# Vector-engine ordering in the FFN weight-quantisation phase (`_p45_quant`)

A Trainium2 kernel in raw Bass for eight cores, reviewed for correctness before it was run.

## The reference

~~~python
import numpy as np
import jax
import jax.numpy as jnp
def _softmax(x, axis=-1):
    return jax.nn.softmax(x, axis=axis)
def _gelu(x):
    return jax.nn.gelu(x, approximate=True)
def _silu(x):
    return jax.nn.silu(x)
def _sigmoid(x):
    return jax.nn.sigmoid(x)
def _layernorm(x, axis=-1, eps=1e-5):
    m = jnp.mean(x, axis=axis, keepdims=True)
    v = jnp.var(x, axis=axis, keepdims=True)
    return (x - m) / jnp.sqrt(v + eps)
def _scatter_add(tgt, idx, src, axis=0):
    return tgt.at[idx].add(src)
def _segment_sum(src, seg, n):
    return jax.ops.segment_sum(src, seg, n)
kernel_name = 'mk_sandwich_d1_jaxref_1024_c514d4'
def setup_inputs(seed: int = 0):
    np.random.seed(seed)
    _w = jnp.asarray
    def _L0_attn_setup():
        import jax, jax.numpy as jnp
        import numpy as np
        EMBED = 1024
        N_HEAD = 16
        HEAD_DIM = EMBED // N_HEAD
        key = jax.random.key(seed)
        ks = jax.random.split(key, 9)
        def xavier(k, shape, fan_in, fan_out):
            bound = float(np.sqrt(6.0 / (fan_in + fan_out)))
            return jax.random.uniform(k, shape, jnp.float32, -bound, bound)
        x = jax.random.normal(ks[0], (4, 2048, EMBED), jnp.float32)
        wq = xavier(ks[1], (N_HEAD, EMBED, HEAD_DIM), EMBED, HEAD_DIM)
        wk = xavier(ks[2], (N_HEAD, EMBED, HEAD_DIM), EMBED, HEAD_DIM)
        wv = xavier(ks[3], (N_HEAD, EMBED, HEAD_DIM), EMBED, HEAD_DIM)
        bq = jnp.zeros((N_HEAD, 1, HEAD_DIM), jnp.float32)
        bk = jnp.zeros((N_HEAD, 1, HEAD_DIM), jnp.float32)
        bv = jnp.zeros((N_HEAD, 1, HEAD_DIM), jnp.float32)
        bnd = 1.0 / float(np.sqrt(EMBED))
        wo = jax.random.uniform(ks[4], (EMBED, EMBED), jnp.float32, -bnd, bnd)
        bo = jax.random.uniform(ks[5], (EMBED,), jnp.float32, -bnd, bnd)
        return {'x': x, 'wq': wq, 'bq': bq, 'wk': wk, 'bk': bk, 'wv': wv, 'bv': bv, 'wo': wo, 'bo': bo}
    _L0_attn_in = _L0_attn_setup()
    def _L0_ffn_setup():
        import jax, jax.numpy as jnp
        import numpy as np
        B, S, D_MODEL, D_HIDDEN = (4, 2048, 1024, 4096)
        def act_quant(x):
            scale = 127.0 / jnp.clip(jnp.max(jnp.abs(x), axis=-1, keepdims=True), 1e-05)
            return jnp.clip(jnp.round(x * scale), -128, 127) / scale
        def weight_quant(w):
            scale = 1.0 / jnp.clip(jnp.mean(jnp.abs(w)), 1e-05)
            return jnp.clip(jnp.round(w * scale), -1, 1) / scale
        def bit_linear(x, w):
            xq = x + jax.lax.stop_gradient(act_quant(x) - x)
            wq = w + jax.lax.stop_gradient(weight_quant(w) - w)
            return jnp.einsum('bsd,hd->bsh', xq, wq)
        def depthwise_conv1d(x_bcl, w, b):
            y = jax.lax.conv_general_dilated(x_bcl, w, window_strides=(1,), padding=[(1, 1)], dimension_numbers=('NCH', 'OIH', 'NCH'), feature_group_count=x_bcl.shape[1])
            return y + b[None, :, None]
        key = jax.random.key(seed)
        ks = jax.random.split(key, 5)
        lim1 = 1.0 / np.sqrt(D_MODEL)
        lim2 = 1.0 / np.sqrt(D_HIDDEN)
        limc = 1.0 / np.sqrt(3.0)
        return {'x': jax.random.normal(ks[0], (B, S, D_MODEL), dtype=jnp.float32), 'w1': jax.random.uniform(ks[1], (D_HIDDEN, D_MODEL), jnp.float32, -lim1, lim1), 'conv_w': jax.random.uniform(ks[2], (D_HIDDEN, 1, 3), jnp.float32, -limc, limc), 'conv_b': jax.random.uniform(ks[3], (D_HIDDEN,), jnp.float32, -limc, limc), 'w2': jax.random.uniform(ks[4], (D_MODEL, D_HIDDEN), jnp.float32, -lim2, lim2)}
    _L0_ffn_in = _L0_ffn_setup()
    _d = {
        "L0_attn_x": _L0_attn_in["x"],
        "L0_attn_wq": _L0_attn_in["wq"],
        "L0_attn_bq": _L0_attn_in["bq"],
        "L0_attn_wk": _L0_attn_in["wk"],
        "L0_attn_bk": _L0_attn_in["bk"],
        "L0_attn_wv": _L0_attn_in["wv"],
        "L0_attn_bv": _L0_attn_in["bv"],
        "L0_attn_wo": _L0_attn_in["wo"],
        "L0_attn_bo": _L0_attn_in["bo"],
        "L0_ffn_w1": _L0_ffn_in["w1"],
        "L0_ffn_conv_w": _L0_ffn_in["conv_w"],
        "L0_ffn_conv_b": _L0_ffn_in["conv_b"],
        "L0_ffn_w2": _L0_ffn_in["w2"],
    }
    _x0 = _d["L0_attn_x"]
    _d["L0_attn_x"] = jax.random.normal(jax.random.fold_in(jax.random.key(seed), 1), (16, 2048, 1024), dtype=_x0.dtype)
    del _x0
    return _d
def reference(L0_attn_x, L0_attn_wq, L0_attn_bq, L0_attn_wk, L0_attn_bk, L0_attn_wv, L0_attn_bv, L0_attn_wo, L0_attn_bo, L0_ffn_w1, L0_ffn_conv_w, L0_ffn_conv_b, L0_ffn_w2):
    def _L0_attn_ref(x, wq, bq, wk, bk, wv, bv, wo, bo):
        import jax, jax.numpy as jnp
        import numpy as np
        EMBED = 1024
        N_HEAD = 16
        HEAD_DIM = EMBED // N_HEAD
        q = jnp.einsum('bsd,hde->bhse', x, wq) + bq
        k = jnp.einsum('bsd,hde->bhse', x, wk) + bk
        v = jnp.einsum('bsd,hde->bhse', x, wv) + bv
        scale = 1.0 / jnp.sqrt(jnp.asarray(q.shape[-1], q.dtype))
        scores = jax.nn.softmax(jnp.einsum('bhse,bhte->bhst', q, k) * scale, axis=-1)
        att = jnp.einsum('bhst,bhte->bhse', scores, v)
        b, h, s, e = att.shape
        att = att.transpose(0, 2, 1, 3).reshape(b, s, h * e)
        return att @ wo.T + bo
    def _L0_ffn_ref(x, w1, conv_w, conv_b, w2):
        import jax, jax.numpy as jnp
        import numpy as np
        B, S, D_MODEL, D_HIDDEN = (4, 2048, 1024, 4096)
        def act_quant(x):
            scale = 127.0 / jnp.clip(jnp.max(jnp.abs(x), axis=-1, keepdims=True), 1e-05)
            return jnp.clip(jnp.round(x * scale), -128, 127) / scale
        def weight_quant(w):
            scale = 1.0 / jnp.clip(jnp.mean(jnp.abs(w)), 1e-05)
            return jnp.clip(jnp.round(w * scale), -1, 1) / scale
        def bit_linear(x, w):
            xq = x + jax.lax.stop_gradient(act_quant(x) - x)
            wq = w + jax.lax.stop_gradient(weight_quant(w) - w)
            return jnp.einsum('bsd,hd->bsh', xq, wq)
        def depthwise_conv1d(x_bcl, w, b):
            y = jax.lax.conv_general_dilated(x_bcl, w, window_strides=(1,), padding=[(1, 1)], dimension_numbers=('NCH', 'OIH', 'NCH'), feature_group_count=x_bcl.shape[1])
            return y + b[None, :, None]
        h = bit_linear(x, w1)
        h = depthwise_conv1d(h.transpose(0, 2, 1), conv_w, conv_b)
        h = h.transpose(0, 2, 1)
        h = jax.nn.silu(h)
        return bit_linear(h, w2)
    x = L0_attn_x
    x = x + _layernorm(_L0_attn_ref(_layernorm(x, axis=-1), L0_attn_wq, L0_attn_bq, L0_attn_wk, L0_attn_bk, L0_attn_wv, L0_attn_bv, L0_attn_wo, L0_attn_bo), axis=-1)
    x = x + _layernorm(_L0_ffn_ref(_layernorm(x, axis=-1), L0_ffn_w1, L0_ffn_conv_w, L0_ffn_conv_b, L0_ffn_w2), axis=-1)
    return x
~~~

## The kernel before

This version failed with a data race:

~~~text
RaceCondition: Single-core race (core 0)
WRITE(c1b) without proper synchronization with prior op READ(c1b) which is DVE instruction #791, but this WRITE is only synchronized with DVE instructions through #790.
Prior Instruction I-8514 : DVE TensorScalarPtr out=[dt.bfloat16@s0_w1q_set:[[32768, 128], [1, 2048]]] in=[dt.bfloat16@c1b_set:[[2048, 128], [1, 2048]], -1, dt.bfloat16@c2b_set:[[2048, 128], [1, 2048]]] op0=AluOpType.add reverse0=False op1=AluOpType.add reverse1=False apply_transpose=False is_tensor_scalar_addr=False is_scalar_tensor_tensor=True is_tensor_tensor_scan=False negate_second_output=False  update:S[p45_vector_done]++1
Current Instruction I-8516 : DVE TensorScalarPtr out=[dt.bfloat16@c1b_set:[[2048, 128], [1, 2048]]] in=[dt.float32@wst_set+2048:[[4096, 128], [1, 2048]], dt.float32@swcol_sb_set:[[2, 128], [1, 1]], 0.5] op0=AluOpType.mult reverse0=False op1=AluOpType.is_ge reverse1=False apply_transpose=False is_tensor_scalar_addr=False is_scalar_tensor_tensor=False is_tensor_tensor_scan=False negate_second_output=False  update:S[p45_vector_done]++1
~~~

Parts that the change does not touch are left out, as marked.

~~~python
import numpy as np
import ml_dtypes
import concourse.bass as bass
import concourse.mybir as mybir
from concourse.bass_utils import run_bass_kernel_spmd
F32 = mybir.dt.float32
BF16 = mybir.dt.bfloat16
I32 = mybir.dt.int32
AF = mybir.ActivationFunctionType
ALU = mybir.AluOpType
AX = mybir.AxisListType
NCORES = 8
SEQS = 2
S = 2048
D = 1024
H = 16
E = 64
DH = 4096
NT = S // 128
DC = D // 128
HC = DH // 128
VW = H * (E + 1)
Q = 1024
_CACHE = {}
# ... lines 25 to 31 left out
def build_nc():
# ... lines 33 to 35 left out
    dr["x"] = nc.dram_tensor("x", [SEQS, S, D], F32, kind="ExternalInput")
    for n, shp in [("wq_t", [D, D]), ("wk_t", [D, D]), ("wv_t", [D, D]),
# ... lines 38 to 42 left out
        dr[n] = nc.dram_tensor(n, shp, F32, kind="ExternalInput")
    dr["eye16"] = nc.dram_tensor("eye16", [128, 128], BF16, kind="ExternalInput")
    dr["out"] = nc.dram_tensor("out", [SEQS, S, D], F32, kind="ExternalOutput")
    dr["x2scr"] = nc.dram_tensor("x2scr", [SEQS, S, D], F32, kind="Internal")
    dr["fscr"] = nc.dram_tensor("fscr", [S, D], F32, kind="Internal")
    dr["w1qscr"] = nc.dram_tensor("w1qscr", [128, DC * DH], BF16, kind="Internal")
    dr["w2qscr"] = nc.dram_tensor("w2qscr", [128, HC * D], BF16, kind="Internal")
    for n, shp, dt in [("ones32", [128, 128], F32), ("eye16", [128, 128], BF16),
# ... lines 51 to 59 left out
        sb[n] = nc.alloc_sbuf_tensor(n + "_sb", shp, dt)
# ... lines 61 to 65 left out
def _p0(ctx):
    nc, dr, sb = ctx.nc, ctx.dr, ctx.sb
    cst = nc.alloc_semaphore("p0_const_loaded")
    bias = nc.alloc_semaphore("p0_bias_loaded")
    w_in = [nc.alloc_semaphore("p0_w_in0"), nc.alloc_semaphore("p0_w_in1")]
    ones = nc.alloc_semaphore("p0_ones_set")
    vd = nc.alloc_semaphore("p0_vector_done")
    pe = nc.alloc_semaphore("p0_matmul_done")
    chunks = [("w1_t", c * 128, DH, 0) for c in range(DC)] + \
             [("w2_t", c * 128, D, 1) for c in range(HC)]
    with (
        nc.sbuf_tensor("p0st", [128, 2 * DH], F32) as p0st,
        nc.psum_tensor("p0ps", [128, 8], F32) as p0ps,
# ... lines 79 to 132 left out
def _seq(ctx, s):
    nc = ctx.nc
    with (
        nc.sbuf_tensor(f"s{s}_xqfm", [128, DC * S], BF16) as xqfm,
        nc.sbuf_tensor(f"s{s}_ivfm", [128, S], F32) as ivfm,
    ):
        with nc.sbuf_tensor(f"s{s}_big32", [128, DC * S], BF16) as big32:
            with (
                nc.sbuf_tensor(f"s{s}_qpk", [128, DC * S], BF16) as qpk,
                nc.sbuf_tensor(f"s{s}_kpk", [128, DC * S], BF16) as kpk,
                nc.sbuf_tensor(f"s{s}_vsb", [128, NT * VW], BF16) as vsb,
# ... lines 144 to 149 left out
        with (
            nc.sbuf_tensor(f"s{s}_w1q", [128, DC * DH], BF16) as w1q,
            nc.sbuf_tensor(f"s{s}_w2q", [128, HC * D], BF16) as w2q,
# ... lines 153 to 159 left out
def _p1_ln1(ctx, s, xn1):
    nc, dr, sb = ctx.nc, ctx.dr, ctx.sb
    x_in = [nc.alloc_semaphore(f"s{s}p1_x_in0"), nc.alloc_semaphore(f"s{s}p1_x_in1")]
    vd = nc.alloc_semaphore(f"s{s}p1_vector_done")
    sd = nc.alloc_semaphore(f"s{s}p1_sqrt_done")
    tr = nc.alloc_semaphore(f"s{s}p1_transposed")
    st6, st2, sdc = sb["st6"], sb["st2"], sb["sdc"]
    with (
        nc.sbuf_tensor(f"s{s}_xint", [128, 2 * D], F32) as xint,
        nc.sbuf_tensor(f"s{s}_xn1t", [128, D], BF16) as xn1t,
        nc.psum_tensor(f"s{s}_p1ps", [128, D], BF16) as p1ps,
# ... lines 171 to 213 left out
def _p2_qk(ctx, s, xn1, qpk, kpk, wt):
    nc, dr, sb = ctx.nc, ctx.dr, ctx.sb
    w_in = [nc.alloc_semaphore(f"s{s}p2_wq_in"), nc.alloc_semaphore(f"s{s}p2_wk_in")]
    mm = nc.alloc_semaphore(f"s{s}p2_matmul_done")
    ev = nc.alloc_semaphore(f"s{s}p2_evacuated")
    wv_in = nc.alloc_semaphore(f"s{s}p2_wv_in")
    with (
        nc.psum_tensor(f"s{s}_qps0", [128, S], F32) as qps0,
        nc.psum_tensor(f"s{s}_qps1", [128, S], F32) as qps1,
# ... lines 223 to 265 left out
def _p2_v(ctx, s, xn1, vsb, wt):
    nc, sb = ctx.nc, ctx.sb
    mm = nc.alloc_semaphore(f"s{s}p2v_matmul_done")
    ev = nc.alloc_semaphore(f"s{s}p2v_evacuated")
    v4 = vsb[:].rearrange("p (kt h e) -> p kt h e", kt=NT, h=H)
    with (
        nc.psum_tensor(f"s{s}_vps0", [128, D], F32) as vps0,
        nc.psum_tensor(f"s{s}_vps1", [128, D], F32) as vps1,
# ... lines 274 to 301 left out
def _p3_attn(ctx, s, qpk, kpk, vsb, attn, ivr):
    nc, sb = ctx.nc, ctx.sb
    init = nc.alloc_semaphore(f"s{s}p3_rows_set")
    qa_in = nc.alloc_semaphore(f"s{s}p3_q_odd_in")
    ka_in = nc.alloc_semaphore(f"s{s}p3_k_odd_in")
    odd_out = nc.alloc_semaphore(f"s{s}p3_odd_moved")
    vd = nc.alloc_semaphore(f"s{s}p3_vector_done")
    mx = nc.alloc_semaphore(f"s{s}p3_bound_done")
    sc = nc.alloc_semaphore(f"s{s}p3_scores_done")
    av = nc.alloc_semaphore(f"s{s}p3_attv_done")
    bc = nc.alloc_semaphore(f"s{s}p3_inverse_spread")
    ex = nc.alloc_semaphore(f"s{s}p3_exp_done")
# ... lines 314 to 343 left out
    with (
        nc.sbuf_tensor(f"s{s}_pt", [128, 3 * S], BF16) as pt,
        nc.sbuf_tensor(f"s{s}_oddh", [64, S], BF16) as oddh,
        nc.sbuf_tensor(f"s{s}_qa", [65, 2 * S], BF16) as qa,
        nc.sbuf_tensor(f"s{s}_ka", [65, 2 * S], BF16) as ka,
        nc.sbuf_tensor(f"s{s}_mke", [64, 65], BF16) as mke,
        nc.psum_tensor(f"s{s}_sc0", [128, Q], F32) as sc0,
        nc.psum_tensor(f"s{s}_sc1", [128, Q], F32) as sc1,
        nc.psum_tensor(f"s{s}_atps", [65, S], F32) as atps,
# ... lines 353 to 507 left out
                        scores(h, kt, j)
                attv(h, 0, 0)
                attv(h, 0, 1)
                for kt in range(3, NT):
                    if kt == 7 and h >= 1:
                        spread(h - 1)
                    for j in range(2):
                        scores(h, kt, j)
                        attv(h, kt - 2, j)
                for j in range(2):
                    attv(h, NT - 2, j)
                    attv(h, NT - 1, j)
            spread(H - 1)
def _p4_proj_ln(ctx, s, attn, xqfm, ivfm):
    nc, dr, sb = ctx.nc, ctx.dr, ctx.sb
    wo_in = nc.alloc_semaphore(f"s{s}p4_wo_in")
    x_in = [nc.alloc_semaphore(f"s{s}p4_x_in0"), nc.alloc_semaphore(f"s{s}p4_x_in1")]
    x2_out = [nc.alloc_semaphore(f"s{s}p4_x2_out0"), nc.alloc_semaphore(f"s{s}p4_x2_out1")]
    mm = nc.alloc_semaphore(f"s{s}p4_proj_done")
    tr = nc.alloc_semaphore(f"s{s}p4_transposed")
    rw = nc.alloc_semaphore(f"s{s}p4_scale_row")
    vd = nc.alloc_semaphore(f"s{s}p4_vector_done")
    sd = nc.alloc_semaphore(f"s{s}p4_sqrt_done")
    st6, st2, sdc, ivrow = sb["st6"], sb["st2"], sb["sdc"], sb["ivrow"]
    NV = 26
    with (
        nc.sbuf_tensor(f"s{s}_wo", [128, DC * D], BF16) as wo,
        nc.sbuf_tensor(f"s{s}_xint2", [128, 2 * D], F32) as xint2,
        nc.sbuf_tensor(f"s{s}_ao", [128, D], F32) as ao,
        nc.sbuf_tensor(f"s{s}_x2t", [128, 2 * D], F32) as x2t,
        nc.sbuf_tensor(f"s{s}_xn2", [128, D], F32) as xn2,
        nc.sbuf_tensor(f"s{s}_yq", [128, D], F32) as yq,
        nc.sbuf_tensor(f"s{s}_qi32", [128, D], I32) as qi32,
        nc.sbuf_tensor(f"s{s}_r0f", [128, D], F32) as r0f,
        nc.sbuf_tensor(f"s{s}_dbf", [128, D], F32) as dbf,
        nc.sbuf_tensor(f"s{s}_f1f", [128, D], F32) as f1f,
        nc.sbuf_tensor(f"s{s}_xqt", [128, D], BF16) as xqt,
        nc.psum_tensor(f"s{s}_op0", [128, D], F32) as op0,
        nc.psum_tensor(f"s{s}_op1", [128, D], F32) as op1,
        nc.psum_tensor(f"s{s}_trp", [128, D], BF16) as trp,
        nc.psum_tensor(f"s{s}_ivt", [1, 128], F32) as ivt,
        nc.psum_tensor(f"s{s}_ivb", [128, 128], F32) as ivb,
        nc.Block() as blk,
    ):
        ops = (op0, op1)
        def half(t, i):
            return t[:, (i % 2) * D:(i % 2) * D + D]
        @blk.gpsimd
        def _(g):
            g.dma_start(wo[:].rearrange("p (c d) -> p c d", c=DC),
                        dr["wo_t"][:].rearrange("(c p) d -> p c d", p=128)).then_inc(wo_in, 16)
        @blk.sync
        def _(sp):
            def spill(i):
                sp.wait_ge(vd, NV * i + 7)
                sp.dma_start(dr["x2scr"][s, i * 128:(i + 1) * 128, :], half(x2t, i)
                             ).then_inc(x2_out[i % 2], 16)
            for i in range(NT):
                if i >= 2:
                    sp.wait_ge(vd, NV * (i - 2) + 7)
                sp.dma_start(half(xint2, i), dr["x"][s, i * 128:(i + 1) * 128, :]
                             ).then_inc(x_in[i % 2], 16)
                if i >= 1:
                    spill(i - 1)
            spill(NT - 1)
            for b in range(2):
                sp.wait_ge(x2_out[b], 16 * (NT // 2))
        @blk.scalar
        def _(a):
            for i in range(NT):
                for k in (4, 10):
                    a.wait_ge(vd, NV * i + k)
                    a.activation(sdc[:, 0:1], st2[:, 1:2], AF.Sqrt, bias=1e-5).then_inc(sd)
        @blk.tensor
        def _(t):
            t.wait_ge(wo_in, 16)
            for i in range(NT):
                n = NV * i
                if i >= 2:
                    t.wait_ge(vd, NV * (i - 2) + 1)
                for c in range(DC):
                    for nb in range(2):
                        ins = t.matmul(ops[i % 2][:, nb * 512:(nb + 1) * 512],
                                       attn[:, c * S + i * 128:c * S + i * 128 + 128],
                                       wo[:, c * D + nb * 512:c * D + (nb + 1) * 512],
                                       start=(c == 0), stop=(c == DC - 1))
                ins.then_inc(mm)
                t.wait_ge(vd, n + 23)
                for c in range(DC):
                    ins = t.transpose(trp[:, c * 128:(c + 1) * 128],
                                      xqt[:, c * 128:(c + 1) * 128], sb["eye16"][:])
                ins.then_inc(tr)
                t.transpose(ivt[0:1, :], sb["invsx16"][:, i:i + 1], sb["eye32"][:]).then_inc(rw)
                t.wait_ge(vd, n + 25)
                t.matmul(ivb[:], sb["ones32"][0:1, :], ivrow[0:1, :],
                         start=True, stop=True).then_inc(rw)
        @blk.vector
        def _(v):
            def stats(src, n):
                v.bn_stats(st6[:, 0:6], src[:, 0:512]).then_inc(vd)
                v.bn_stats(st6[:, 6:12], src[:, 512:1024]).then_inc(vd)
                v.wait_ge(vd, n + 2)
                v.bn_aggr(st2[:], st6[:]).then_inc(vd)
            for i in range(NT):
                n = NV * i
                x2 = half(x2t, i)
                v.wait_ge(mm, i + 1)
                v.tensor_tensor(ao[:], ops[i % 2][:], sb["bo"][:], ALU.add).then_inc(vd)
                v.wait_ge(vd, n + 1)
                stats(ao[:], n + 1)
                v.wait_ge(sd, 2 * i + 1)
                v.reciprocal(sdc[:, 1:2], sdc[:, 0:1]).then_inc(vd)
                v.wait_ge(vd, n + 5)
                v.tensor_scalar(yq[:], ao[:], st2[:, 0:1], sdc[:, 1:2],
                                ALU.subtract, ALU.mult).then_inc(vd)
                v.wait_ge(vd, n + 6)
                v.wait_ge(x_in[i % 2], 16 * (i // 2 + 1))
                if i >= 2:
                    v.wait_ge(x2_out[i % 2], 16 * (i // 2))
                v.tensor_add(x2, yq[:], half(xint2, i)).then_inc(vd)
                v.wait_ge(vd, n + 7)
                stats(x2, n + 7)
                v.wait_ge(sd, 2 * i + 2)
                v.reciprocal(sdc[:, 1:2], sdc[:, 0:1]).then_inc(vd)
                v.wait_ge(vd, n + 11)
                v.tensor_scalar(xn2[:], x2, st2[:, 0:1], sdc[:, 1:2],
                                ALU.subtract, ALU.mult).then_inc(vd)
                v.wait_ge(vd, n + 12)
                v.reduce_max(sdc[:, 2:3], xn2[:], AX.X, apply_absolute_value=True).then_inc(vd)
                v.wait_ge(vd, n + 13)
                v.tensor_scalar_max(sdc[:, 3:4], sdc[:, 2:3], 1e-5).then_inc(vd)
                v.wait_ge(vd, n + 14)
                v.reciprocal(sdc[:, 4:5], sdc[:, 3:4]).then_inc(vd)
                v.wait_ge(vd, n + 15)
                v.tensor_scalar_mul(sdc[:, 5:6], sdc[:, 4:5], 127.0).then_inc(vd)
                v.tensor_scalar_mul(sb["invsx16"][:, i:i + 1], sdc[:, 3:4],
                                    1.0 / 127.0).then_inc(vd)
                v.wait_ge(vd, n + 17)
                v.tensor_scalar_mul(yq[:], xn2[:], sdc[:, 5:6]).then_inc(vd)
                v.wait_ge(vd, n + 18)
                v.tensor_copy(qi32[:], yq[:]).then_inc(vd)
                v.wait_ge(vd, n + 19)
                v.tensor_scalar(r0f[:], qi32[:], -1.0, None, ALU.add).then_inc(vd)
                v.wait_ge(vd, n + 20)
                v.tensor_sub(dbf[:], yq[:], r0f[:]).then_inc(vd)
                v.wait_ge(vd, n + 21)
                v.scalar_tensor_tensor(f1f[:], dbf[:], 1.5, r0f[:],
                                       ALU.is_gt, ALU.add).then_inc(vd)
                v.wait_ge(vd, n + 22)
                if i >= 1:
                    v.wait_ge(tr, i)
                v.scalar_tensor_tensor(xqt[:], dbf[:], 0.5, f1f[:],
                                       ALU.is_ge, ALU.add).then_inc(vd)
                v.wait_ge(tr, i + 1)
                v.tensor_copy(chunks3(xqfm, DC)[:, :, i * 128:(i + 1) * 128],
                              chunks3(trp, DC)).then_inc(vd)
                v.wait_ge(rw, 2 * i + 1)
                v.tensor_copy(ivrow[0:1, :], ivt[0:1, :]).then_inc(vd)
                v.wait_ge(rw, 2 * i + 2)
                v.tensor_copy(ivfm[:, i * 128:(i + 1) * 128], ivb[:]).then_inc(vd)
def _p45_reload(ctx, w1q, w2q):
    nc, dr = ctx.nc, ctx.dr
    w_in = nc.alloc_semaphore("p45_weights_back")
    with nc.Block() as blk:
        @blk.sync
        def _(sp):
            sp.dma_start(w1q[:], dr["w1qscr"][:]).then_inc(w_in, 16)
            sp.dma_start(w2q[:], dr["w2qscr"][:]).then_inc(w_in, 16)
            sp.wait_ge(w_in, 32)
def _p45_quant(ctx, w1q, w2q):
    nc, dr, sb = ctx.nc, ctx.dr, ctx.sb
    w_in = [nc.alloc_semaphore("p45_w_in0"), nc.alloc_semaphore("p45_w_in1")]
    vd = nc.alloc_semaphore("p45_vector_done")
    st = nc.alloc_semaphore("p45_stored")
    jobs = [("w1_t", c * 128, hc * 2048, 2048, 0, w1q, c * DH + hc * 2048)
            for c in range(DC) for hc in range(2)]
    jobs += [("w2_t", c * 128, 0, D, 1, w2q, c * D) for c in range(HC)]
    with (
        nc.sbuf_tensor("wst", [128, 2 * 2048], F32) as wst,
        nc.sbuf_tensor("c1b", [128, 2048], BF16) as c1b,
        nc.sbuf_tensor("c2b", [128, 2048], BF16) as c2b,
        nc.Block() as blk,
    ):
        @blk.sync
        def _(sp):
            for j, (src, r0, c0, ncol, scol, dst, dcol) in enumerate(jobs):
                if j >= 2:
                    sp.wait_ge(vd, 3 * (j - 2) + 2)
                sp.dma_start(wst[:, (j % 2) * 2048:(j % 2) * 2048 + ncol],
                             dr[src][r0:r0 + 128, c0:c0 + ncol]).then_inc(w_in[j % 2], 16)
            sp.wait_ge(vd, 3 * len(jobs))
            sp.dma_start(dr["w1qscr"][:], w1q[:]).then_inc(st, 16)
            sp.dma_start(dr["w2qscr"][:], w2q[:]).then_inc(st, 16)
            sp.wait_ge(st, 32)
        @blk.vector
        def _(v):
            for j, (src, r0, c0, ncol, scol, dst, dcol) in enumerate(jobs):
                stg = wst[:, (j % 2) * 2048:(j % 2) * 2048 + ncol]
                scale = sb["swcol"][:, scol:scol + 1]
                v.wait_ge(w_in[j % 2], 16 * (j // 2 + 1))
                v.tensor_scalar(c1b[:, 0:ncol], stg, scale, 0.5,
                                ALU.mult, ALU.is_ge).then_inc(vd)
                v.tensor_scalar(c2b[:, 0:ncol], stg, scale, -0.5,
                                ALU.mult, ALU.is_gt).then_inc(vd)
                v.wait_ge(vd, 3 * j + 2)
                v.scalar_tensor_tensor(dst[:, dcol:dcol + ncol], c1b[:, 0:ncol], -1.0,
                                       c2b[:, 0:ncol], ALU.add, ALU.add).then_inc(vd)
def _p5_ffn(ctx, s, xqfm, ivfm, w1q, w2q):
    nc, dr, sb = ctx.nc, ctx.dr, ctx.sb
    hm = nc.alloc_semaphore(f"s{s}p5_h_done")
    row = nc.alloc_semaphore(f"s{s}p5_scale_row")
    fm = nc.alloc_semaphore(f"s{s}p5_f_done")
    vd = nc.alloc_semaphore(f"s{s}p5_vector_done")
    sl = nc.alloc_semaphore(f"s{s}p5_silu_done")
    gd = nc.alloc_semaphore(f"s{s}p5_pool_done")
    f_out = nc.alloc_semaphore(f"s{s}p5_f_stored")
    sdc, ivrow, iwcol = sb["sdc"], sb["ivrow"], sb["iwcol"]
    vn = {}
    n = 0
    for i in range(NT):
        for cc in range(HC):
            n += 1
            if i == 0 or i == NT - 1:
                n += 1
            vn["evac", i * HC + cc] = n
            if cc % 4 == 3:
                n += 6
                vn["conv", i * 8 + cc // 4] = n
        n += 8
        vn["scale", i] = n
        for g in range(8):
            vn["round", i * 8 + g] = n
            n += 4
            vn["gq", i * 8 + g] = n
        n += 1
        vn["f", i] = n
    with (
        nc.sbuf_tensor(f"s{s}_hgr", [128, 2 * 4 * 130], BF16) as hgr,
        nc.sbuf_tensor(f"s{s}_tmpg", [128, 512], BF16) as tmpg,
        nc.sbuf_tensor(f"s{s}_tcv", [128, HC * 128], BF16) as tcv,
        nc.sbuf_tensor(f"s{s}_gq", [128, 2 * 512], BF16) as gqb,
        nc.sbuf_tensor(f"s{s}_gmax", [128, 128], F32) as gmax,
        nc.sbuf_tensor(f"s{s}_sgb", [128, 128], F32) as sgb,
        nc.sbuf_tensor(f"s{s}_yb", [128, 512], F32) as yb,
        nc.sbuf_tensor(f"s{s}_qi2", [128, 512], I32) as qi2,
        nc.sbuf_tensor(f"s{s}_r02", [128, 512], F32) as r02,
        nc.sbuf_tensor(f"s{s}_db2", [128, 512], F32) as db2,
        nc.sbuf_tensor(f"s{s}_f12", [128, 512], F32) as f12,
        nc.sbuf_tensor(f"s{s}_ft", [128, D], F32) as ft,
        nc.psum_tensor(f"s{s}_hps0", [128, 130], F32) as hps0,
        nc.psum_tensor(f"s{s}_hps1", [128, 130], F32) as hps1,
        nc.psum_tensor(f"s{s}_fp0", [128, D], F32) as fp0,
        nc.psum_tensor(f"s{s}_fp1", [128, D], F32) as fp1,
        nc.psum_tensor(f"s{s}_tmp", [128, 128], F32) as tmps,
        nc.Block() as blk,
    ):
        hps, fps = (hps0, hps1), (fp0, fp1)
        def span(i):
            return (1 if i == 0 else 0), (129 if i == NT - 1 else 130), i * 128 - 1
        @blk.tensor
        def _(t):
            for i in range(NT):
                j0, j1, t0 = span(i)
                for cc in range(HC):
                    idx = i * HC + cc
                    if idx >= 2:
                        t.wait_ge(vd, vn["evac", idx - 2])
                    for dc in range(DC):
                        ins = t.matmul(hps[cc % 2][:, j0:j1],
                                       w1q[:, dc * DH + cc * 128:dc * DH + cc * 128 + 128],
                                       xqfm[:, dc * S + t0 + j0:dc * S + t0 + j1],
                                       start=(dc == 0), stop=(dc == DC - 1))
                    ins.then_inc(hm)
                t.wait_ge(vd, vn["scale", i] - 7)
                t.transpose(tmps[:], gmax[:], sb["eye32"][:]).then_inc(row)
                t.wait_ge(vd, vn["scale", i] - 2)
                t.transpose(tmps[0:1, :], sdc[:, 5:6], sb["eye32"][:]).then_inc(row)
                t.wait_ge(vd, vn["scale", i] - 1)
                t.matmul(tmps[:], sb["ones32"][0:1, :], ivrow[0:1, :],
                         start=True, stop=True).then_inc(row)
                for g in range(8):
                    if i >= 2 and g == 0:
                        t.wait_ge(vd, vn["f", i - 2])
                    t.wait_ge(vd, vn["gq", i * 8 + g])
                    for cc4 in range(4):
                        cc = g * 4 + cc4
                        for nb in range(2):
                            gc = (g % 2) * 512 + cc4 * 128
                            ins = t.matmul(fps[i % 2][:, nb * 512:(nb + 1) * 512],
                                           gqb[:, gc:gc + 128],
                                           w2q[:, cc * D + nb * 512:cc * D + (nb + 1) * 512],
                                           start=(cc == 0), stop=(cc == HC - 1))
                    ins.then_inc(fm)
        @blk.vector
        def _(v):
            for i in range(NT):
                j0, j1, t0 = span(i)
                for cc in range(HC):
                    g, c4 = cc // 4, cc % 4
                    gb = (g % 2) * 520
                    v.wait_ge(hm, i * HC + cc + 1)
                    v.scalar_tensor_tensor(
                        hgr[:, gb + c4 * 130 + j0:gb + c4 * 130 + j1], hps[cc % 2][:, j0:j1],
                        iwcol[:, 0:1], ivfm[:, t0 + j0:t0 + j1], ALU.mult, ALU.mult).then_inc(vd)
                    if i == 0:
                        v.memset(hgr[:, gb + c4 * 130:gb + c4 * 130 + 1], 0.0).then_inc(vd)
                    if i == NT - 1:
                        v.memset(hgr[:, gb + c4 * 130 + 129:gb + c4 * 130 + 130],
                                 0.0).then_inc(vd)
                    if c4 == 3:
                        n = vn["conv", i * 8 + g] - 6
                        hv = [bass.AP(hgr, gb + j, [[1040, 128], [130, 4], [1, 128]])
                              for j in range(3)]
                        wm = [bass.AP(sb["cw"], 12 * g + j, [[3 * HC, 128], [3, 4], [0, 128]])
                              for j in range(3)]
                        cbm = bass.AP(sb["cb"], 4 * g, [[HC, 128], [1, 4], [0, 128]])
                        o3 = bass.AP(tcv, g * 512, [[HC * 128, 128], [128, 4], [1, 128]])
                        tm3 = bass.AP(tmpg, 0, [[512, 128], [128, 4], [1, 128]])
                        v.wait_ge(vd, n)
                        if g == 0 and i >= 1:
                            v.wait_ge(gd, 16 * i)
                        v.tensor_tensor(o3, hv[1], wm[1], ALU.mult).then_inc(vd)
                        v.wait_ge(vd, n + 1)
                        v.tensor_tensor(o3, o3, cbm, ALU.add).then_inc(vd)
                        v.tensor_tensor(tm3, hv[0], wm[0], ALU.mult).then_inc(vd)
                        v.wait_ge(vd, n + 3)
                        v.tensor_tensor(o3, o3, tm3, ALU.add).then_inc(vd)
                        v.wait_ge(vd, n + 4)
                        v.tensor_tensor(tm3, hv[2], wm[2], ALU.mult).then_inc(vd)
                        v.wait_ge(vd, n + 5)
                        v.tensor_tensor(o3, o3, tm3, ALU.add).then_inc(vd)
                n = vn["scale", i] - 8
                v.wait_ge(sl, i + 1)
                v.tensor_reduce(gmax[:], tcv[:].rearrange("p (c t) -> p t c", c=HC), AX.X,
                                ALU.max, apply_absolute_value=True).then_inc(vd)
                v.wait_ge(row, 3 * i + 1)
                v.reduce_max(sdc[:, 2:3], tmps[:], AX.X).then_inc(vd)
                v.wait_ge(vd, n + 2)
                v.tensor_scalar_max(sdc[:, 3:4], sdc[:, 2:3], 1e-5).then_inc(vd)
                v.wait_ge(vd, n + 3)
                v.reciprocal(sdc[:, 4:5], sdc[:, 3:4]).then_inc(vd)
                v.wait_ge(vd, n + 4)
                v.tensor_scalar_mul(sdc[:, 5:6], sdc[:, 4:5], 127.0).then_inc(vd)
                v.tensor_scalar_mul(sdc[:, 6:7], sdc[:, 3:4], 1.0 / 127.0).then_inc(vd)
                v.wait_ge(row, 3 * i + 2)
                v.tensor_copy(ivrow[0:1, :], tmps[0:1, :]).then_inc(vd)
                v.wait_ge(row, 3 * i + 3)
                v.tensor_copy(sgb[:], tmps[:]).then_inc(vd)
                for g in range(8):
                    k = i * 8 + g
                    n = vn["round", k]
                    gq4 = gqb[:, (g % 2) * 512:(g % 2) * 512 + 512]
                    v.wait_ge(gd, 2 * k + 1)
                    v.tensor_copy(qi2[:], yb[:]).then_inc(vd)
                    v.wait_ge(vd, n + 1)
                    v.tensor_scalar(r02[:], qi2[:], -1.0, None, ALU.add).then_inc(vd)
                    v.wait_ge(gd, 2 * k + 2)
                    v.scalar_tensor_tensor(f12[:], db2[:], 1.5, r02[:],
                                           ALU.is_gt, ALU.add).then_inc(vd)
                    v.wait_ge(vd, n + 3)
                    if g >= 2:
                        v.wait_ge(fm, k - 1)
                    v.scalar_tensor_tensor(gq4, db2[:], 0.5, f12[:],
                                           ALU.is_ge, ALU.add).then_inc(vd)
                v.wait_ge(fm, 8 * (i + 1))
                if i >= 1:
                    v.wait_ge(f_out, 16 * i)
                v.tensor_scalar(ft[:], fps[i % 2][:], sdc[:, 6:7], iwcol[:, 1:2],
                                ALU.mult, ALU.mult).then_inc(vd)
        @blk.scalar
        def _(a):
            for i in range(NT):
                a.wait_ge(vd, vn["conv", i * 8 + 7])
                a.activation(tcv[:], tcv[:], AF.Silu).then_inc(sl)
        @blk.gpsimd
        def _(g_):
            sgv = bass.AP(sgb, 0, [[128, 128], [0, 4], [1, 128]])
            yb3, db3 = chunks3(yb, 4), db2
            for i in range(NT):
                g_.wait_ge(vd, vn["scale", i])
                for g in range(8):
                    k = i * 8 + g
                    if g >= 1:
                        g_.wait_ge(gd, 2 * k)
                    g_.tensor_tensor(yb3, chunks3(tcv[:, g * 512:(g + 1) * 512], 4), sgv,
                                     ALU.mult).then_inc(gd)
                    if k >= 1:
                        g_.wait_ge(vd, vn["gq", k - 1])
                    g_.wait_ge(vd, vn["round", k] + 2)
                    g_.tensor_sub(db3[:], yb[:], r02[:]).then_inc(gd)
                g_.wait_ge(vd, vn["f", i])
                g_.dma_start(dr["fscr"][i * 128:(i + 1) * 128, :], ft[:]).then_inc(f_out, 16)
            g_.wait_ge(f_out, 16 * NT)
def _p6_ln(ctx, s):
    nc, dr, sb = ctx.nc, ctx.dr, ctx.sb
    f_in = [nc.alloc_semaphore(f"s{s}p6_f_in0"), nc.alloc_semaphore(f"s{s}p6_f_in1")]
    x_in = [nc.alloc_semaphore(f"s{s}p6_x_in0"), nc.alloc_semaphore(f"s{s}p6_x_in1")]
    o_out = [nc.alloc_semaphore(f"s{s}p6_out0"), nc.alloc_semaphore(f"s{s}p6_out1")]
    vd = nc.alloc_semaphore(f"s{s}p6_vector_done")
    sd = nc.alloc_semaphore(f"s{s}p6_sqrt_done")
    st6, st2, sdc = sb["st6"], sb["st2"], sb["sdc"]
    with (
        nc.sbuf_tensor(f"s{s}_frl", [128, 2 * D], F32) as frl,
        nc.sbuf_tensor(f"s{s}_x2rl", [128, 2 * D], F32) as x2rl,
        nc.sbuf_tensor(f"s{s}_fn", [128, D], F32) as fn,
        nc.sbuf_tensor(f"s{s}_outt", [128, 2 * D], F32) as outt,
# ... lines 914 to 1004 left out
~~~

## The change

`_p45_quant` streams `w1_t` and `w2_t` through a two-half staging buffer, turns each slab into ternary bf16 weights with two threshold compares and one combine, and saves the result to DRAM for the second sequence. The compare results sit in single scratch tiles, `c1b` and `c2b`, shared by all jobs. The change makes each job after the first wait for the previous job's three Vector instructions before it writes the scratch again. This orders the reuse that the race report named.

~~~diff
--- before.py
+++ after.py
@@ -704,8 +704,10 @@
             for j, (src, r0, c0, ncol, scol, dst, dcol) in enumerate(jobs):
                 stg = wst[:, (j % 2) * 2048:(j % 2) * 2048 + ncol]
                 scale = sb["swcol"][:, scol:scol + 1]
                 v.wait_ge(w_in[j % 2], 16 * (j // 2 + 1))
+                if j >= 1:
+                    v.wait_ge(vd, 3 * j)
                 v.tensor_scalar(c1b[:, 0:ncol], stg, scale, 0.5,
                                 ALU.mult, ALU.is_ge).then_inc(vd)
                 v.tensor_scalar(c2b[:, 0:ncol], stg, scale, -0.5,
                                 ALU.mult, ALU.is_gt).then_inc(vd)
~~~

## The check

The check is the build for the chip, then a run in the instruction-level simulator with its race detector on. The run must end, and the outputs must be finite and agree with the reference within bounds. The ways it can end:

A. it passes
B. a data race: two accesses to the same memory (SBUF, PSUM or DRAM) that nothing orders, a PSUM bank conflict among them
C. a semaphore race: a wait that different increments can meet, or an increment or clear that is not ordered with a wait and can change what the wait sees
D. deadlock or hang: instructions wait on each other for ever, whether the build finds the cycle, the simulator stops, or the run times out
E. NaN or inf turns up in an output or on the way
F. wrong values: finite, but they differ from the reference by more than the check allows
G. a read of memory that was never written or still holds another tile's data, or an access out of bounds
H. the build refuses the kernel: no space, an operand or instruction that the hardware rules do not allow, or a check of the builder such as low-precision accumulation
I. the chip stops the program with an error

## The review, before the run

**The reported hazard.** Job j increments `vd` three times, so its combine, which reads `c1b` and `c2b`, is increment 3j+3. Previously job j+1 wrote `c1b` after a wait reaching only 3j+2. That matches the report: #791 is the combine, and the write was ordered only through #790. The new line `v.wait_ge(vd, 3 * j)` in job j covers jobs 0 to j-1 completely. At j=1 it waits for 3, exactly that combine. `c2b` is written after the same wait, so its reuse is closed too. `v.wait_ge(vd, 3 * j + 2)` still orders the compares before the combine.

**Deadlock in this block.** By the time Vector reaches job j it has issued 3j increments with no later dependency, so the wait can be met. Sync waits for `3 * (j - 2) + 2`, which belongs to an earlier job. There are 16+32=48 jobs, and the final `3 * len(jobs)` is 144, the exact total.

**Staging.** The load for job j+2 waits for both compares of job j, and Vector had waited on that half's `w_in` before them. Each half has its own semaphore, so loads do not share a count. The stores follow vd=144, and `st` is waited at the full 32. Destinations are disjoint and fill `w1q` and `w2q`.

**`_p5_ffn`, which the failed run had not reached.**
- Counts: an evacuation adds one (two on the first and last i), the convolution six, scale eight, each rounding group four and `ft` one. These match the `vn` table.
- `hgr`: group g rewrites the half read by group g-2, and the conv of g-1 has waited `vd >= n`, which lies past it. At a new i, the scale stage's `n + 2` wait covers group 7.
- `tmpg` and `tcv`: each dependent step has its own wait. Rewriting `tcv` follows `gd >= 16 * i`, and GpSimd makes 16 increments per i.
- `yb`: GpSimd rewrites it only after `round + 2` of the previous group, past the `qi2` copy. `db2` waits for `gq` of k-1.
- `qi2`, `r02`, `f12`: the waits `n + 1`, `n + 3` and the `gd` waits cover every reuse on Vector.
- `gqb`: `fm >= k - 1` means group k-2 is consumed; for g=0 and 1 the earlier `fm >= 8 * (i + 1)` suffices.
- `tmps`: three writes per i, each after the previous read, by waits at scale-7, -2 and -1.
- `ft`: Vector waits `f_out >= 16 * i` before rewriting.

**PSUM.** `hps0` and `hps1` alternate while Tensor writes one and Vector reads the other, so they need separate banks. With allocation rounded up to banks, the block uses 1+1+2+2+1=7 of 8. If allocation were packed, `fp0` would start at byte 1040 and its 512-column outputs would straddle a bank. The Trainium skill's PSUM page limits a matmul output to one bank. The earlier version got through the build, which favours rounding, though the allocator is not shown.

**Shapes and initialisation.** The first tile covers columns 1 to 129 and zeroes 0. The last covers 0 to 128 and zeroes 129. The `xqfm` slices stay within 0 to 2047. The conv views end at element 1039 of 1040.

**Numerics.** Two compares minus one give -1, 0 or 1, exact in bf16. Away from ties, the rounding correction works whether the int32 conversion truncates or rounds. Quantised integers up to 127 are exact in bf16. The bf16 attention and conv intermediates can flip rounding decisions in both quantisers, and the output bounds are not shown.

**Least trust.** `_p6_ln` is mostly omitted and was not reached by the failed run; a reuse omission like the one just repaired could sit there. Next comes the final comparison, because no output had been compared. The second sequence reloads from DRAM with a plain full wait.

Chances: A 67%, B 11%, C 2%, D 3%, E 2%, F 11%, G 2%, H 1%, I 1%.

Forecast: A

## The result

The version passed the check. It also gave the right result on a Trainium2 chip.

## Why

**The reported place, shown by two runs.** The earlier report has the combine writing the start of `w1q`, which is job 0 (`dcol` 0), as DVE #791. The conflicting write of `c1b` reads `wst` at +2048, the odd half, so it belongs to job 1.

Job 0's last wait was `v.wait_ge(vd, 3 * j + 2)` with value 2, which covers the two compares but not the combine. The new `v.wait_ge(vd, 3 * j)` asks for 3 in job 1, and the third increment is the combine's own. The line precedes both compares, so `c1b` and `c2b` are both free when they are written. In the printed `_p45_quant` this is the only difference between the version that raced and the one that passed.

**Nearby slips, not run.**
- `3 * j - 1` would ask for 2 in job 1, the same coverage as before.
- `3 * j + 1` would make Vector wait for a compare that stands later in its own stream, and it would stop.
- With the wait between the two compares, `c2b` would be covered and `c1b` would still race.

**The staging buffer.** From job 2 on, a load into a half of `wst` waits for `3 * (j - 2) + 2`, which covers both compares of the job that last read that half. Each half has its own semaphore, so `16 * (j // 2 + 1)` cannot be met by the other half's load. The final `3 * len(jobs)` is 144 for 48 jobs, and only then are `w1q` and `w2q` stored.

**Reuse in `_p5_ffn`.** The failed run stopped before this phase, so the first evidence for it is the pass.
- `hgr` has two halves. Group g rewrites the half that group g-2 read. The `v.wait_ge(vd, n)` before the convolution of group g-1 already counts the six increments of g-2's convolution.
- `qi2` is rewritten after `v.wait_ge(gd, 2 * k + 1)`. GpSimd reaches that increment only after its earlier wait for `vn["round", k] + 2` of the group before, so the old `qi2` has been read.
- `f12` is rewritten after `v.wait_ge(vd, n + 1)` of its group, which lies past the previous group's last read.
- `gqb` is protected from `g` = 2 on by `v.wait_ge(fm, k - 1)`, meaning that Tensor has finished group k-2; for `g` = 0 and 1 the earlier `v.wait_ge(fm, 8 * (i + 1))` covers it.

Of these waits, `v.wait_ge(fm, k - 1)` set one increment lower would reopen a hazard of the repaired kind, a write over a half of `gqb` that Tensor may still be reading. `v.wait_ge(vd, n)`, `v.wait_ge(gd, 2 * k + 1)` and `v.wait_ge(vd, n + 1)` set one lower would still cover the reuse named here, but would let an instruction read its input before the producer is known to have finished (not run).

**Numerics.** For a scaled weight x, the combine gives (x >= 0.5) - 1 + (x > -0.5), which is 1, 0 or -1, all exact in bf16. It differs from rounding half to even at exact +0.5 and -0.5. The activation rounding is right away from ties whether the int32 copy truncates or rounds. At a tie such as 3.5, truncation would give 3 where the reference gives 4. The comparison passed, so whatever ties occurred stayed within bounds.

**What is not settled.** The pass covers the phases whose code is partly omitted, including `_p6_ln`, but it does not say which of their lines carry the ordering. The error margin is not shown. Separate PSUM banks for `hps0` and `hps1` follow from allocation rounded to banks, which fits the pass but is not printed.

## On a chip

The chip gave the right result here, so for this run little is left open, though one run does not exercise every relative timing of the engines. The Trainium skill's page "VectorE: DVE Perf Modes" reports stale same-engine read-after-write on trn2 without a semaphore. It gives no measurement for a write after a read, so nothing shown says whether the earlier version would have gone wrong on silicon.

## The review in hindsight

The forecast was right. The deciding step was the count "At j=1 it waits for 3, exactly that combine", matched against the report's #790 and #791, together with the remark that `c2b` is written after the same wait. The second useful step was to treat `_p5_ffn` as unproven because the failed run had stopped before it, and to check most of the reused buffers there against the waits that order them.

One small gap is in the numerics: "Two compares minus one give -1, 0 or 1" is true, but it leaves out that exact ties at half go differently from the reference. `ALU.is_ge` with 0.5 shows this by reading. It did not matter to the result. The doubt kept for `_p6_ln` and for the output bounds was fair, since neither could be closed from the printed code.

## What to carry to other kernels

When one scratch tile serves every trip of a loop, check that the next trip's first write waits for the count of the last reader, not merely of the last producer, even when one engine does both. Take the increments per trip, put the first repeated trip into the wait expression, and see which instruction's increment it names. After a race is repaired, read the phases that the failed run never reached with the same count, because the earlier report says nothing about them.
